# A change to a kernel

A Trainium2 kernel in raw Bass. Each change is traced through the code before it is run; then its result is given, and at the end why.

## The inputs

From the reference program:

~~~python
kernel_name = 'mk_cond_resid_d4_seqx_r4_1ca3c1'
~~~

The reference program's inputs, by name, type and shape:

~~~text
x: float32 [32, 64, 1024]
itok_B_0_15: int32 [32]
itok_B_2_6: int32 [32]
itok_B_78_3631: int32 [32]
itok_B_0_31: int32 [32]
L0_cond_weights: float32 [16, 64, 64]
L1_cond_W_gate: float32 [2752, 1024]
L1_cond_W_up: float32 [2752, 1024]
L1_cond_W_down: float32 [1024, 2752]
L1_cond_A_gate: float32 [1, 16, 16, 1024]
L1_cond_B_gate: float32 [1, 16, 2752, 16]
L1_cond_A_up: float32 [1, 16, 16, 1024]
L1_cond_B_up: float32 [1, 16, 2752, 16]
L1_cond_A_down: float32 [1, 16, 16, 2752]
L1_cond_B_down: float32 [1, 16, 1024, 16]
L2_cond_log_dt: float32 [64]
L2_cond_C: float32 [64, 64, 2]
L2_cond_log_A_real: float32 [64, 64]
L2_cond_A_imag: float32 [64, 64]
L2_cond_D: float32 [64]
L3_cond_weights: float32 [32, 64, 64]
L3_cond_biases: float32 [32, 1, 64]
~~~

## The kernel

This version passes the check below. Parts that the changes do not touch are left out, as marked.

~~~python
from contextlib import ExitStack
import concourse.bass as bass
import numpy as np
from concourse import mybir
ALU = mybir.AluOpType
ACT = mybir.ActivationFunctionType
F32 = mybir.dt.float32
F32R = mybir.dt.float32r
I32 = mybir.dt.int32
P = 128
B, C, T = 32, 64, 1024
F, RANK = 2752, 16
NCOND, NLORA, NSUBJ = 16, 16, 32
NST = 64
NCH = 4
CB = B // NCH
TOK = CB * C
KB = T // P
PAIRS = B // 2
CP = CB // 2
FULL = F // P
# ... lines 22 to 39 stand in the diff
def build(nc, x, cond, lora, length, subj, w0, wgu, wd, agu, ad, bgu, bd, log_dt, c_ri, log_ar, a_im,
          d_skip, w3, bias, out):
    ctx = ExitStack()
    with ctx:
        def sem(name):
            return ctx.enter_context(nc.semaphore(name))
        def dram(name, shape):
# ... lines 47 to 54 stand in the diff
        def place(at, items):
            tiles = []
            for name, shape, dt in items:
                tiles.append(nc.alloc_sbuf_tensor_at(name, shape, dt, offset=at))
# ... lines 59 to 77 stand in the diff
        (ex_x, ex_k, ex_r, ex_p, ex_t, ex_i), at = place(at, [
            (n, [P, 2, C], I32 if n == "ex_i" else F32) for n in "ex_x ex_k ex_r ex_p ex_t ex_i".split()])
        s |= {"dt_": ex_x[:, 0, :], "ea": ex_x[:, 1, :]}
        (jj, ph, drow, last, dexp, vv, ve, uu, ue, ux, rr, ksb, kzero), _ = place(at, [
            ("jj", [P, LS], F32), ("ph", [P, 1], F32), ("drow", [1, C], F32),
            ("last", [1, LS], F32), ("dexp", [1, C, LS], F32),
# ... lines 84 to 93 stand in the diff
        par_in = sem("par_in")
        consts = sem("consts")
        w0_in = sem("w0_in")
        w0_ready = sem("w0_ready")
# ... lines 98 to 103 stand in the diff
        l0_lo = sem("l0_lo")
        raw_in = [sem(f"raw_in{i}") for i in range(2)]
        hi_done = [sem(f"hi_done{i}") for i in range(2)]
        lo_done = [sem(f"lo_done{i}") for i in range(2)]
        unit_done = [sem(f"unit_done{i}") for i in range(2)]
        t_step = sem("t_step")
        t_ready = sem("t_ready")
        silu_done = sem("silu_done")
        mul_done = sem("mul_done")
        act_hi_done = sem("act_hi_done")
        act_done = sem("act_done")
# ... lines 115 to 121 stand in the diff
        x1_in = sem("x1_in")
        toep_in = [sem(f"toep_in{i}") for i in range(TRING)]
        ug_ready = sem("ug_ready")
# ... lines 125 to 133 left out
        CREDIT_CONV, CREDIT_Y, CREDIT_X1 = TRING, 2, 2
# ... lines 135 to 137 left out
        xr = x.rearrange("(c q p) t -> c p q t", c=NCH, q=CP)
        outr = out.rearrange("(n p) t -> n p t", p=P)
        def split_views(u):
# ... lines 141 to 157 stand in the diff
                for q in range(CP):
                    if not (isinstance(c, int) and c == 0):
                        sp.wait_ge(l0_done, (c - 1) * CP + q + 1)
                    sp.dma_start(xn[:, q, :], xr[c, :, q, :]).then_inc(x_in[q], 16)
            def load_unit(c, u, parts):
                i = u % 2
                sp.wait_ge(lo_done[i], nth(c, u))
                for dst, src in parts:
                    sp.dma_start(dst, src).then_inc(raw_in[i], 16)
# ... lines 167 to 173 stand in the diff
                                      agu_of[c, :, u * n + g * n // 2:u * n + (g + 1) * n // 2])
                                     for g in range(2)])
                with sp.Fori(0, FULL) as f:
# ... lines 177 to 187 stand in the diff
                    dst = flat(u % 2, 0, CB * w).rearrange("p (b w) -> p b w", w=w)
                    load_unit(c, u, [(dst[:, b:b + CB // 2, :],
                                      ad_of[c, :, b:b + CB // 2, k0 * RANK:k1 * RANK])
# ... lines 191 to 221 stand in the diff
            for i in range(2):
                sp.wait_ge(out_stored[i], 16 * PAIRS // 2)
        @block.gpsimd
        def _(pool):
            pool.dma_start(ids[0:1, 0, :], cond).then_inc(ids_in, 16)
            pool.dma_start(ids[0:1, 1, :], lora).then_inc(ids_in, 16)
            pool.dma_start(ids[0:1, 2, :], subj).then_inc(ids_in, 16)
            made = [0]
            def const(ins):
                ins.then_inc(consts, 1)
                made[0] += 1
                pool.wait_ge(consts, made[0])
            def select(tile, op, fill, base, pattern, m):
                const(pool.affine_select(out=tile, in_=tile, compare_op=op, fill=fill, base=base,
                                         pattern=pattern, channel_multiplier=m))
# ... lines 237 to 240 left out
            const(pool.memset(last[:, :], 0.0))
            const(pool.memset(last[0:1, LS - 1:LS], 1.0))
            const(pool.memset(dexp[:, :, :], 0.0))
# ... lines 244 to 289 stand in the diff
                    pool.wait_ge(conv_done, g * URING + (j + 1 - URING + CREDIT_CONV))
                    pool.tensor_copy(ug[:, j, :, :].rearrange("p l (c b) -> p l c b", c=NCH),
                                     x1h[:, :, :, :, g * URING + j]).then_inc(ug_ready, 1)
        @block.scalar
        def _(act):
            def load(dst, src):
                act.dma_start(dst, src).then_inc(par_in, 16)
# ... lines 297 to 299 left out
            for g in range(2):
                rows = slice(64 * g, 64 * g + 64)
# ... lines 302 to 321 left out
            act.dma_start(k_dram[:, T:KROW], kzero[:, :]).then_inc(k_stored, 16)
            act.dma_start(k_dram[:, 0:T].rearrange("h (a j) -> a h j", j=LS), ksb[:, :, :]).then_inc(k_stored, 16)
            def hi(c, u):
                i = u % 2
# ... lines 326 to 335 stand in the diff
                for q in range(CP):
                    act.wait_ge(l0_done, c * CP + q + 1)
                    b = L0B + 2 * (q % 2)
                    act.activation(xhi[:, :, q * P:(q + 1) * P],
                                   ps[:, b:b + 2, :].rearrange("p b (k m) -> p (b k) m", m=P),
                                   ACT.Copy).then_inc(l0_hi, 1)
                with act.Fori(0, FULL) as f:
# ... lines 343 to 349 stand in the diff
                    act.activation(silu[:, :], ps[:, GATE, :], ACT.Silu).then_inc(silu_done, 1)
                u = 2 + GU - 1
                hi(c, u)
                hi(c, u + 1)
                act.wait_ge(unit_done[0], nth(c, u) + 1)
                act.wait_ge(mul_done, c * FB + FULL + 1)
                act.activation(silu[0:REST, :], ps[0:REST, GATE, :], ACT.Silu).then_inc(silu_done, 1)
# ... lines 357 to 362 stand in the diff
                hi(c, U_DOWN + 1)
                with act.Fori(0, KB // 2 - 1) as h:
                    for par in range(2):
                        for i in range(2):
# ... lines 367 to 379 stand in the diff
                    act.wait_ge(conv_done, g * TRING + (j + 1))
                    act.activation(toep[:, j, :], rtoep[:, j, ::-1], ACT.Copy).then_inc(toep_ready, 1)
            for n in range(PAIRS):
# ... lines 383 to 386 left out
                act.activation(x2n[:, n % 2, :], ps[:, b:b + 2, :].rearrange("p a t -> p (a t)"),
                               ACT.Copy).then_inc(x2n_ready, 1)
        @block.tensor
        def _(pe):
            def products(bank, w, nblk, r_hi, r_lo, start, stop, first=0):
                for k in range(first, first + nblk):
                    for n, (wt, r) in enumerate(((whi, r_hi), (whi, r_lo), (wlo, r_hi))):
                        ins = pe.matmul(bank, wt[:, w, k, :], r(k), start=start and k == first and n == 0,
                                        stop=stop and k == first + nblk - 1 and n == 2)
                return ins
            pe.wait_ge(kg, KG_UV)
            per_bank = 512 // LS
            for h in range(C):
# ... lines 400 to 403 left out
                ins = pe.matmul(ps[0:LS, h // per_bank, hb * LS:(hb + 1) * LS], uu[:, h, :], vv[:, h, :],
                                start=False, stop=hb == per_bank - 1)
            ins.then_inc(kg, 1)
            pe.wait_ge(w0_ready, 1)
            with pe.Fori(0, NCH) as c:
                pe.wait_ge(x1_ready, c * KB + CREDIT_X1)
                for q in range(CP):
                    pe.wait_ge(x_in[q], c * 16 + 16)
                    if q >= 2:
                        pe.wait_ge(l0_lo, c * CP + q - 1)
                    b = L0B + 2 * (q % 2)
# ... lines 415 to 421 stand in the diff
                    pe.wait_ge(l0_lo, c * CP + 2 * u + 2)
                    pe.wait_ge(lo_done[u], nth(c, u) + 1)
                    t0 = u * TOK // 2
                    products(ps[:, DOWN + u, 0:TOK // 2], u, KB, lambda k: xhi[:, k, t0:t0 + TOK // 2],
                             lambda k: xlo[:, k, t0:t0 + TOK // 2], True, True).then_inc(unit_done[u], 1)
                def x_hi(k):
# ... lines 428 to 436 stand in the diff
                    pe.wait_ge(lo_done[0], nth(c, 2) + f + 1)
                    products(ps[:, GATE, :], 0, KB, x_hi, x_lo, True, False)
                    pe.wait_ge(t_ready, c * 5 + 5)
                    lora_b(ps[:, GATE, :], 0, KB, 0).then_inc(unit_done[0], 1)
                    pe.wait_ge(mul_done, c * FB + f + 1)
                    pe.wait_ge(lo_done[1], nth(c, 2) + f + 1)
                    products(ps[:, UP, :], 1, KB, x_hi, x_lo, True, False)
                    lora_b(ps[:, UP, :], 1, KB, 1).then_inc(unit_done[1], 1)
                u = 2 + GU - 1
# ... lines 446 to 477 stand in the diff
                    pe.wait_ge(toep_ready, h + (1 + TRING))
                    pe.wait_ge(ug_ready, h + 1)
                    pe.wait_ge(y_done, h + (1 + CREDIT_Y - 2))
                    y = ps[:, j % 2, 0:KB * B]
                    u = ug[:, j % URING, :, :].rearrange("p l b -> p (l b)")
                    for d in range(KB):
                        ins = pe.matmul(y[:, d * B:], toep[:, j, d * P:(d + 1) * P], u[:, 0:(KB - d) * B],
                                        start=d == 0, stop=d == KB - 1)
                    ins.then_inc(conv_done, 1)
            pe.wait_ge(x2_done, C + CREDIT_Y)
            pe.wait_ge(w3_ready, 1)
            def turn(n):
                if n >= 2:
                    pe.wait_ge(x2n_ready, n - 1)
                for k in range(KB):
                    ins = pe.transpose(ps[:, 2 * (n % 2) + k // 4, (k % 4) * P:(k % 4) * P + P],
                                       x1s[:, n // CP, k, (n % CP) * P:(n % CP) * P + P], ident[:, :])
                ins.then_inc(turned, 1)
            turn(0)
            for n in range(PAIRS):
                if n + 1 < PAIRS:
                    turn(n + 1)
                pe.wait_ge(x2n_ready, n + 1)
# ... lines 501 to 507 stand in the diff
        def _(dve):
            for i in range(2):
                dve.sem_inc(lo_done[i], 1)
                dve.sem_inc(unit_done[i], 1)
                dve.sem_inc(x1_stored[i], 16)
            dve.sem_inc(silu_done, 1)
            dve.sem_inc(mul_done, 1)
            dve.sem_inc(act_done, 1)
            dve.sem_inc(t_ready, 1)
            dve.sem_inc(x2_done, CREDIT_Y)
            dve.sem_inc(x1_ready, CREDIT_X1)
            dve.sem_inc(conv_done, CREDIT_CONV)
            dve.sem_inc(toep_ready, TRING)
            dve.sem_inc(y_done, CREDIT_Y)
            step = [0]
            def did(ins):
                ins.then_inc(kg, 1)
# ... lines 525 to 643 left out
            after()
            did(tt(uu[:, :, :], uu[:, :, :], ux[:, :, :], ALU.add))
# ... lines 646 to 707 stand in the diff
                    dve.wait_ge(l0_hi, c * CP + q + 1)
                    b = L0B + 2 * (q % 2)
                    sl = slice(q * P, (q + 1) * P)
# ... lines 711 to 730 stand in the diff
                            gate_up(c, f - 1, full, ps[:, UP, :])
                u = 2 + GU - 1
                lo(c, u)
                dve.wait_ge(unit_done[1], nth(c, u - 1) + 1)
                gate_up(c, FULL - 1, full, ps[:, UP, :])
                lo(c, u + 1)
                lo(c, u + 2)
                gate_up(c, FULL, slice(0, REST), ps[REST:P, GATE, :])
# ... lines 739 to 768 stand in the diff
                    h = g * 2 + j
                    dve.wait_ge(conv_done, h + (1 + CREDIT_CONV))
# ... lines 771 to 775 left out
                    tt(xh, xh, yv[:, j, :, :].rearrange("p l (c b) -> p l c b", c=NCH),
                       ALU.add).then_inc(x2_done, 1)
            for n in range(PAIRS):
# ... lines 779 to 781 left out
                ts(ostage[:, n % 2, :], ps[:, 4 + 2 * (n % 2):6 + 2 * (n % 2), :].rearrange("p a t -> p (a t)"),
                   bcol[:, n:n + 1], None, ALU.add).then_inc(out_ready, 1)
def blocks(a, n):
    return a.reshape(n, P, -1).transpose(1, 0, 2)
def kernel(x, itok_B_0_15, itok_B_2_6, itok_B_78_3631, itok_B_0_31, L0_cond_weights, L1_cond_W_gate,
# ... lines 787 to 792 left out
    cut = FULL * P
# ... lines 794 to 798 left out
    wgu = w.reshape(KB, P, GU, P).transpose(2, 1, 0, 3)
    bg = n(L1_cond_B_gate)[0].transpose(0, 2, 1).reshape(NLORA * RANK, F)
# ... lines 801 to 815 stand in the diff
        "w0": n(L0_cond_weights), "wgu": wgu, "wd": wd, "agu": agu, "ad": ad, "bgu": bgu, "bd": bd,
        "log_dt": n(L2_cond_log_dt), "c_ri": n(L2_cond_C).transpose(2, 1, 0), "log_ar": n(L2_cond_log_A_real).T,
# ... lines 818 to 828 left out
~~~

## The check

Each version is built for the chip and then run in the instruction-level simulator with its race detector on. The run must end, and the outputs must be finite and agree with the reference within bounds. A version can fail by a data race, a semaphore race, a deadlock, NaN or inf, wrong values, a read of memory that it has not written, or a refusal by the build. The simulator fills memory that was never written with NaN and refuses most reads of bytes that still belong to an earlier tile.

## Change 1, to the kernel above

~~~diff
--- before.py
+++ after.py
@@ -22,18 +22,20 @@
 REST = F - FULL * P
 FB = FULL + 1
 GU = 2 * FULL + 1
-HALF = FB // 2
+D0 = 12
+HB = CB // 2
+HT = TOK // 2
 AD_UNITS = ((0, 8), (8, 15), (15, 22))
 UNITS = 2 + GU + len(AD_UNITS) + 2 * KB
 U_DOWN = 2 + GU + len(AD_UNITS)
 US = UNITS // 2
-assert REST * 2 == P and UNITS % 2 == 0 and U_DOWN % 2 == 0 and TOK == 512
+assert REST * 2 == P and HB * RANK * 2 == P and UNITS % 2 == 0 and U_DOWN % 2 == 0 and TOK == 512
 LS = 32
 KROW = T + P
 TRING, URING = 4, 4
 ROUND = 1.5 * 2.0 ** 23
 LN2_HI, LN2_LO = 0.693359375, -2.12194440e-4
-CONSTS_KERNEL, CONSTS = 6, 19
+CONSTS_KERNEL, CONSTS = 6, 16
 KG_TH, KG_EXP, KG_SIN = 17, 24, 42
 KG_UV = 83
 TWO_PI = 6.283185
@@ -47,8 +49,8 @@
             return nc.dram_tensor(name, shape, F32).ap()
         agu_of = dram("agu_of_batches", (NCH, P, CB * 2 * KB * RANK))
         ad_of = dram("ad_of_batches", (NCH, P, CB, FB * RANK))
-        bgu_of = dram("bgu_of_batches", (NCH, P, (GU + 1) * P))
-        bd_of = dram("bd_of_batches", (NCH, P, T))
+        bgu_of = dram("bgu_of_batches", (NCH, P, GU + 1, 2, P))
+        bd_of = dram("bd_of_batches", (NCH, P, KB, 2, P))
         x1_dram = dram("x1_dram", (NCH, P, KB, TOK))
         k_dram = dram("k_dram", (C, KROW))
         base = (nc.sbuf_base + 63) // 64 * 64
@@ -59,19 +61,25 @@
                 at += (int(np.prod(shape[1:])) * 4 + 63) // 64 * 64
             assert at <= nc.sbuf_usable_end, (at, nc.sbuf_usable_end)
             return tiles, at
-        (ids, ident, w0bd, mask4, mask8, len_i, len_f), at = place(base, [
-            ("ids", [1, 4, B], I32), ("ident", [P, P], F32), ("w0bd", [P, PAIRS, P], F32),
-            ("mask4", [P, CB // 2], F32), ("mask8", [P, CB], F32),
-            ("len_i", [P, B], I32), ("len_f", [P, B], F32)])
+        (ids, ident, wbd, mask4, len_i, len_f, mask, bcol, ug), at = place(base, [
+            ("ids", [1, 4, B], I32), ("ident", [P, P], F32), ("wbd", [P, PAIRS, P], F32),
+            ("mask4", [P, HB], F32),
+            ("len_i", [P, B], I32), ("len_f", [P, B], F32),
+            ("mask", [P, KB, B], F32), ("bcol", [P, PAIRS], F32), ("ug", [P, URING, KB, B], F32)])
         stage_base = at
-        (xn, xhi, xlo, raw, whi, wlo, t_hi, t_lo, t32, silu, act32, x1out), at = place(stage_base, [
-            ("xn", [P, CP, T], F32), ("xhi", [P, KB, TOK], F32R), ("xlo", [P, KB, TOK], F32R),
+        (xn,), at = place(stage_base, [("xn", [P, CP, T], F32)])
+        (t32, silu, act32, x1out, spare), at = place(at, [
+            ("t32", [P, TOK], F32), ("silu", [P, TOK], F32), ("act32", [P, TOK], F32),
+            ("x1out", [P, 2, TOK], F32), ("spare", [P, KB - 5, TOK], F32)])
+        (xlo, xhi), raw_base = place(at, [("xlo", [P, KB, TOK], F32R), ("xhi", [P, KB, TOK], F32R)])
+        (x1s,), end = place(stage_base, [("x1s", [P, NCH, KB, TOK], F32)])
+        assert end == raw_base
+        (raw, whi, wlo, t_hl), at = place(raw_base, [
             ("raw", [P, 2, 12, P], F32), ("whi", [P, 2, 12, P], F32R), ("wlo", [P, 2, 12, P], F32R),
-            ("t_hi", [P, 2, TOK], F32R), ("t_lo", [P, 2, TOK], F32R), ("t32", [P, TOK], F32),
-            ("silu", [P, TOK], F32), ("act32", [P, TOK], F32), ("x1out", [P, 2, TOK], F32)])
+            ("t_hl", [P, 2, 2, HT], F32R)])
         act_base = at
         (act_hi, act_lo), at = place(act_base, [
-            ("act_hi", [P, FB, TOK], F32R), ("act_lo", [P, FB, TOK], F32R)])
+            ("act_hi", [P, FB, TOK], F32R), ("act_lo", [P, FULL, TOK], F32R)])
         small = "aim cre cim adt w1 w2 adt32 wc tmp th s1 c1 sh em er ei n2 qr qi cr ci al be".split()
         sm, at = place(act_base, [("s4_" + n, [P, C], F32) for n in small])
         s = dict(zip(small, sm))
@@ -84,10 +92,10 @@
             ("vv", [P, C, LS], F32), ("ve", [P, C, LS], F32), ("uu", [P, C, LS], F32),
             ("ue", [P, C, LS], F32), ("ux", [P, C, LS], F32), ("rr", [P, C, LS], F32),
             ("ksb", [LS, C, LS], F32), ("kzero", [C, P], F32)])
-        (rtoep, toep, mask, yv, ug, bcol, w3bd, x2n, ostage, x1s), _ = place(stage_base, [
-            ("rtoep", [P, TRING, T], F32), ("toep", [P, TRING, T], F32), ("mask", [P, KB, B], F32), ("yv", [P, 2, KB, B], F32),
-            ("ug", [P, URING, KB, B], F32), ("bcol", [P, PAIRS], F32), ("w3bd", [P, PAIRS, P], F32),
-            ("x2n", [P, 2, T], F32), ("ostage", [P, 2, T], F32), ("x1s", [P, NCH, KB, TOK], F32)])
+        (rtoep, toep, yv, x2n, ostage), _ = place(raw_base, [
+            ("rtoep", [P, TRING, T], F32), ("toep", [P, TRING, T], F32), ("yv", [P, 2, KB, B], F32),
+            ("x2n", [P, 2, T], F32), ("ostage", [P, 2, T], F32)])
+        RAW_TILES = 2 * 12 * P // T
         ps = ctx.enter_context(nc.psum_tensor("ps", [P, 8, 512], F32))
         GATE, UP, DOWN, TDB, L0B = 0, 1, 2, 6, 4
         ids_in = sem("ids_in")
@@ -98,6 +106,7 @@
         gathered = sem("gathered")
         kg = sem("kernel_step")
         k_stored = sem("k_stored")
+        silu_table = sem("silu_table")
         x_in = [sem(f"x_in{q}") for q in range(CP)]
         l0_done = sem("l0_done")
         l0_hi = sem("l0_hi")
@@ -115,7 +124,6 @@
         res_step = sem("res_step")
         x1_ready = sem("x1_ready")
         x1_stored = [sem(f"x1_stored{i}") for i in range(2)]
-        conv_init = sem("conv_init")
         mask_ready = sem("mask_ready")
         w3_in = sem("w3_in")
         w3_ready = sem("w3_ready")
@@ -141,17 +149,18 @@
             i = u % 2
             if u < 2:
                 r = raw[:, i, 0:KB, :].rearrange("p a b -> p (a b)").rearrange(
-                    "p (b g k r) -> p g b k r", b=CB // 2, g=2, r=RANK)
-                return [(r[:, g], lambda t, g=g: t[:, i, 0:KB, :].rearrange(
-                    "p k (g b r) -> p g b k r", g=2, r=RANK)[:, g]) for g in range(2)]
+                    "p (b g k r) -> p g b k r", b=HB, g=2, r=RANK)
+                v = [t[:, i, 0:KB, :].rearrange("p k (g b r) -> p g b k r", g=2, r=RANK) for t in (whi, wlo)]
+                return [(r[:, g], v[0][:, g], v[1][:, g]) for g in range(2)]
             if U_DOWN > u >= 2 + GU:
                 k0, k1 = AD_UNITS[u - 2 - GU]
                 n = k1 - k0
                 r = raw[:, i, 0:n, :].rearrange("p a b -> p (a b)").rearrange(
-                    "p (b k r) -> p b k r", b=CB, r=RANK)
-                return [(r, lambda t: t[:, i, 0:n, :].rearrange("p k (b r) -> p b k r", r=RANK))]
-            n = KB + 2 if u == 1 + GU else KB + 1 if u < U_DOWN else HALF + u % 2
-            return [(raw[:, i, 0:n, :], lambda t: t[:, i, 0:n, :])]
+                    "p (f b k r) -> p f b k r", f=2, b=HB, r=RANK)
+                v = [t[:, i, 0:n, :].rearrange("p k (s b r) -> p s b k r", s=2, r=RANK) for t in (whi, wlo)]
+                return [(r[:, f], v[f][:, 0], v[f][:, 1]) for f in range(2)]
+            n = KB + 4 if u == 1 + GU else KB + 2 if u < U_DOWN else D0
+            return [(raw[:, i, 0:n, :], whi[:, i, 0:n, :], wlo[:, i, 0:n, :])]
         @block.sync
         def _(sp):
             def load_x(c):
@@ -167,7 +176,7 @@
             def flat(i, a, b):
                 return raw[:, i, :, :].rearrange("p a b -> p (a b)")[:, a:b]
             def chunk(c, last):
-                sp.wait_ge(gathered, (c * CB + CB) * 16 * 4)
+                sp.wait_ge(gathered, (c * CB + CB) * 16 * 6)
                 n = CB // 2 * 2 * KB * RANK
                 for u in range(2):
                     load_unit(c, u, [(flat(u, g * n // 2, (g + 1) * n // 2),
@@ -177,11 +186,12 @@
                     for g in range(2):
                         sp.wait_ge(lo_done[g], nth(c, 2) + f)
                         sp.dma_start(raw[:, g, 0:KB, :], wgu[2 * f + g]).then_inc(raw_in[g], 16)
-                        sp.dma_start(raw[:, g, KB, :],
-                                     bgu_of[c, :, bass.ds((2 * f + g) * P, P)]).then_inc(raw_in[g], 16)
+                        sp.dma_start(raw[:, g, KB:KB + 2, :], bgu_of[c, :, bass.ds(2 * f + g, 1)].rearrange(
+                            "p o f m -> p (o f) m")).then_inc(raw_in[g], 16)
                 u = 2 + GU - 1
                 load_unit(c, u, [(raw[:, 0, 0:KB, :], wgu[GU - 1]),
-                                 (flat(0, KB * P, (KB + 2) * P), bgu_of[c, :, (GU - 1) * P:(GU + 1) * P])])
+                                 (raw[:, 0, KB:KB + 4, :],
+                                  bgu_of[c, :, GU - 1:GU + 1].rearrange("p o f m -> p (o f) m"))])
                 for n, (k0, k1) in enumerate(AD_UNITS):
                     u = 2 + GU + n
                     w = (k1 - k0) * RANK
@@ -191,31 +201,58 @@
                                      for b in (0, CB // 2)])
                 if not last:
                     load_x(c + 1)
-                with sp.Fori(0, KB) as lb:
+                else:
+                    sp.wait_ge(l0_done, NCH * CP)
+                    for i in range(2):
+                        sp.wait_ge(x1_stored[i], 16 + 16 * (NCH - 1) * KB // 2)
+                    sp.dma_start(x1s[:, 0, :, :], x1_dram[0]).then_inc(x1_in, 16)
+                def load_down(lb):
                     for i in range(2):
                         sp.wait_ge(lo_done[i], nth(c, U_DOWN) + lb)
                         if i == 0:
-                            sp.dma_start(raw[:, 0, 0:6, :], wd[lb, 0, :, 0:6, :]).then_inc(raw_in[0], 16)
-                            sp.dma_start(raw[:, 0, 6:HALF, :], wd[lb, 0, :, 6:HALF, :]).then_inc(raw_in[0], 16)
+                            for k in (0, D0 // 2):
+                                sp.dma_start(raw[:, 0, k:k + D0 // 2, :],
+                                             wd[lb, :, k:k + D0 // 2, :]).then_inc(raw_in[0], 16)
                         else:
-                            sp.dma_start(raw[:, 1, 0:HALF, :], wd[lb, 1]).then_inc(raw_in[1], 16)
-                            sp.dma_start(raw[:, 1, HALF, :],
-                                         bd_of[c, :, bass.ds(lb * P, P)]).then_inc(raw_in[1], 16)
+                            sp.dma_start(raw[:, 1, 0:FB - D0, :], wd[lb, :, D0:FB, :]).then_inc(raw_in[1], 16)
+                            sp.dma_start(raw[:, 1, FB - D0:D0, :], bd_of[c, :, bass.ds(lb, 1)].rearrange(
+                                "p o f m -> p (o f) m")).then_inc(raw_in[1], 16)
+                if not last:
+                    with sp.Fori(0, KB) as lb:
+                        load_down(lb)
+                    return
+                for lb in range(2):
+                    load_down(lb)
+                sp.wait_ge(t_ready, 1 + NCH * 5)
+                sp.wait_ge(act_done, 1 + NCH * FB)
+                sp.dma_start(x1s[:, 1, :, :], x1_dram[1]).then_inc(x1_in, 16)
+                with sp.Fori(2, KB) as lb:
+                    load_down(lb)
             load_x(0)
             with sp.Fori(0, NCH - 1) as c:
                 chunk(c, False)
             chunk(NCH - 1, True)
-            sp.wait_ge(unit_done[1], NCH * US + 1)
+            def load_x1(k0, k1):
+                sp.wait_ge(x1_ready, CREDIT_X1 + (NCH - 1) * KB + k1)
+                sp.dma_start(x1s[:, 2, k0:k1, :], x1_dram[2, :, k0:k1, :]).then_inc(x1_in, 16)
+            kt = bass.AP(k_dram.tensor, 0, [[KROW, C], [1, P], [1, T]])
+            def load_toep(h, j):
+                sp.dma_start(rtoep[:, j, :], kt[h]).then_inc(toep_in[j], 16)
+            load_x1(0, KB - 2)
+            load_x1(KB - 2, KB - 1)
+            sp.wait_ge(k_stored, 32)
             for i in range(2):
-                sp.wait_ge(x1_stored[i], 16 + 16 * NCH * KB // 2)
-            for c in range(NCH):
-                sp.dma_start(x1s[:, c, :, :], x1_dram[c]).then_inc(x1_in, 16)
-            sp.wait_ge(k_stored, 32)
-            kt = bass.AP(k_dram.tensor, 0, [[KROW, C], [1, P], [1, T]])
-            with sp.Fori(0, C // TRING) as g:
+                sp.wait_ge(lo_done[i], 1 + NCH * US)
+            for j in range(RAW_TILES):
+                load_toep(j, j)
+            load_x1(KB - 1, KB)
+            sp.wait_ge(unit_done[1], 1 + NCH * US)
+            for j in range(RAW_TILES, TRING):
+                load_toep(j, j)
+            with sp.Fori(1, C // TRING) as g:
                 for j in range(TRING):
                     sp.wait_ge(toep_ready, g * TRING + (j + 1))
-                    sp.dma_start(rtoep[:, j, :], kt[g * TRING + j]).then_inc(toep_in[j], 16)
+                    load_toep(g * TRING + j, j)
             for n in range(PAIRS):
                 sp.wait_ge(out_ready, n + 1)
                 sp.dma_start(outr[n], ostage[:, n % 2, :]).then_inc(out_stored[n % 2], 16)
@@ -244,46 +281,49 @@
             assert made[0] == CONSTS_KERNEL
             const(pool.memset(ident[:, :], 0.0))
             select(ident[:, :], ALU.not_equal, 1.0, 0, [[-1, P]], 1)
-            halves = [(mask4[64 * g:64 * g + 64, :], CB // 2) for g in range(2)]
-            for m, n in [(mask8[:, :], CB)] + halves:
+            for m in (mask4[0:64, :], mask4[64:P, :]):
                 const(pool.memset(m, 0.5))
-                select(m, ALU.is_ge, 0.0, 0, [[-RANK, n]], 1)
-                select(m, ALU.is_ge, 0.0, RANK - 1, [[RANK, n]], -1)
+                select(m, ALU.is_ge, 0.0, 0, [[-RANK, HB]], 1)
+                select(m, ALU.is_ge, 0.0, RANK - 1, [[RANK, HB]], -1)
             const(pool.memset(kzero[:, :], 0.0))
-            const(pool.memset(w0bd[:, :, :], 0.0))
+            const(pool.memset(wbd[:, :, :], 0.0))
             assert made[0] == CONSTS
             pool.wait_ge(ids_in, 48)
-            w0v = w0bd[:, :, :].rearrange("p n (g d) -> p n g d", g=2)
+            wv = wbd[:, :, :].rearrange("p n (g d) -> p n g d", g=2)
             with pool.Fori(0, PAIRS) as n:
                 for g in range(2):
                     k = pool.value_load(ids[0:1, 0, bass.ds(2 * n + g, 1)], min_val=0, max_val=NCOND - 1)
-                    pool.dma_start(w0v[64 * g:64 * g + 64, bass.ds(n, 1), g, :],
+                    pool.dma_start(wv[64 * g:64 * g + 64, bass.ds(n, 1), g, :],
                                    w0[bass.ds(k, 1)].rearrange("o c d -> c o d")).then_inc(w0_in, 16)
             with pool.Fori(0, NCH) as c:
-                with pool.Fori(0, CB) as b:
-                    k = pool.value_load(ids[0:1, 1, bass.ds(c * CB + b, 1)], min_val=0, max_val=NLORA - 1)
-                    wa = 2 * KB * RANK
-                    pool.dma_start(agu_of[c, :, bass.ds(b * wa, wa)], agu[k]).then_inc(gathered, 16)
-                    pool.dma_start(bgu_of[c, bass.ds(b * RANK, RANK), :], bgu[k]).then_inc(gathered, 16)
-                    pool.dma_start(ad_of[c, :, b, :], ad[k]).then_inc(gathered, 16)
-                    pool.dma_start(bd_of[c, bass.ds(b * RANK, RANK), :], bd[k]).then_inc(gathered, 16)
-                pool.wait_ge(gathered, (c * CB + CB) * 16 * 4)
-            pool.wait_ge(unit_done[1], NCH * US + 1)
-            for i in range(2):
-                pool.wait_ge(x1_stored[i], 16 + 16 * NCH * KB // 2)
-            pool.memset(w3bd[:, :, :], 0.0).then_inc(conv_init, 1)
+                for half in range(2):
+                    with pool.Fori(0, HB) as b:
+                        k = pool.value_load(ids[0:1, 1, bass.ds(c * CB + b + half * HB, 1)], min_val=0,
+                                            max_val=NLORA - 1)
+                        wa = 2 * KB * RANK
+                        pool.dma_start(agu_of[c, :, bass.ds((b + half * HB) * wa, wa)],
+                                       agu[k]).then_inc(gathered, 16)
+                        pool.dma_start(ad_of[c, :, b + half * HB, :], ad[k]).then_inc(gathered, 16)
+                        for twice in range(2):
+                            rows = bass.ds(b * RANK + twice * HB * RANK, RANK)
+                            pool.dma_start(bgu_of[c, rows, :, half, :], bgu[k]).then_inc(gathered, 16)
+                            pool.dma_start(bd_of[c, rows, :, half, :], bd[k]).then_inc(gathered, 16)
+                pool.wait_ge(gathered, (c * CB + CB) * 16 * 6)
             pool.iota(mask[:, :, :], pattern=[[P, KB], [0, B]], base=0, channel_multiplier=1,
                       allow_small_or_imprecise_dtypes=True).then_inc(mask_ready, 1)
-            pool.wait_ge(conv_init, 1)
-            w3v = w3bd[:, :, :].rearrange("p n (g d) -> p n g d", g=2)
+            pool.wait_ge(l0_done, NCH * CP)
             with pool.Fori(0, PAIRS) as n:
                 for g in range(2):
                     k = pool.value_load(ids[0:1, 2, bass.ds(2 * n + g, 1)], min_val=0, max_val=NSUBJ - 1)
-                    pool.dma_start(w3v[64 * g:64 * g + 64, bass.ds(n, 1), g, :],
+                    pool.dma_start(wv[64 * g:64 * g + 64, bass.ds(n, 1), g, :],
                                    w3[bass.ds(k, 1)].rearrange("o c d -> c o d")).then_inc(w3_in, 16)
                     pool.dma_start(bcol[64 * g:64 * g + 64, bass.ds(n, 1)],
                                    bias[bass.ds(k, 1), :].rearrange("o d -> d o")).then_inc(w3_in, 16)
-            pool.wait_ge(x1_in, 16 * NCH)
+            pool.wait_ge(w3_in, 2 * 16 * B)
+            pool.tensor_tensor(wbd[:, :, :], wbd[:, :, :], ident[:, :].unsqueeze(1).to_broadcast([P, PAIRS, P]),
+                               ALU.add).then_inc(w3_ready, 1)
+            pool.wait_ge(x1_in, 16 * 5)
+            pool.wait_ge(x1_ready, CREDIT_X1 + NCH * KB)
             x1h = x1s[:, :, :, :].rearrange("p c l (b h) -> p l c b h", h=C)
             with pool.Fori(0, C // URING) as g:
                 for j in range(URING):
@@ -326,10 +366,12 @@
                 n = nth(c, u)
                 act.wait_ge(raw_in[i], n * 32)
                 act.wait_ge(unit_done[i], n)
-                for r, w in split_views(u):
-                    ins = act.activation(w(whi), r, ACT.Copy)
+                for r, w_hi, _ in split_views(u):
+                    ins = act.activation(w_hi, r, ACT.Copy)
                 ins.then_inc(hi_done[i], 1)
-            with act.Fori(0, NCH) as c:
+            act.activation(silu[0:1, 0:1], drow[0:1, 0:1], ACT.Silu).then_inc(silu_table, 1)
+            act.wait_ge(silu_table, 1)
+            def chunk(c, last):
                 hi(c, 0)
                 hi(c, 1)
                 act.wait_ge(x1_ready, c * KB + CREDIT_X1)
@@ -343,7 +385,7 @@
                     for g in range(2):
                         act.wait_ge(raw_in[g], (nth(c, 2) + f) * 32)
                         act.wait_ge(unit_done[g], nth(c, 2) + f)
-                        act.activation(whi[:, g, 0:KB + 1, :], raw[:, g, 0:KB + 1, :],
+                        act.activation(whi[:, g, 0:KB + 2, :], raw[:, g, 0:KB + 2, :],
                                        ACT.Copy).then_inc(hi_done[g], 1)
                     act.wait_ge(unit_done[0], nth(c, 2) + f + 1)
                     act.wait_ge(mul_done, c * FB + f + 1)
@@ -357,6 +399,8 @@
                 hi(c, u + 2)
                 hi(c, u + 3)
                 def store(lb, par):
+                    if last:
+                        return
                     act.wait_ge(x1_ready, c * KB + lb + (1 + CREDIT_X1))
                     act.dma_start(x1_dram[c, :, lb, :], x1out[:, par, :]).then_inc(x1_stored[par], 16)
                 hi(c, U_DOWN)
@@ -367,13 +411,16 @@
                             n = nth(c, U_DOWN) + h * 2 + (par + 1)
                             act.wait_ge(raw_in[i], n * 32)
                             act.wait_ge(unit_done[i], n)
-                            act.activation(whi[:, i, 0:HALF + i, :], raw[:, i, 0:HALF + i, :],
-                                           ACT.Copy).then_inc(hi_done[i], 1)
+                            act.activation(whi[:, i, :, :], raw[:, i, :, :], ACT.Copy).then_inc(hi_done[i], 1)
                         store(h * 2 + par, par)
                 hi(c, UNITS - 2)
                 hi(c, UNITS - 1)
                 store(KB - 2, 0)
                 store(KB - 1, 1)
+            with act.Fori(0, NCH - 1) as c:
+                chunk(c, False)
+            chunk(NCH - 1, True)
+            act.wait_ge(unit_done[1], 1 + NCH * US)
             with act.Fori(0, C // TRING) as g:
                 for j in range(TRING):
                     act.wait_ge(toep_in[j], g * 16 + 16)
@@ -415,7 +462,7 @@
                     for k in range(KB):
                         ins = pe.matmul(ps[:, b + k // 4, (k % 4) * P:(k % 4) * P + P],
                                         xn[:, q, k * P:(k + 1) * P],
-                                        w0bd[:, bass.ds(c * CP + q, 1), :].rearrange("p o d -> p (o d)"),
+                                        wbd[:, bass.ds(c * CP + q, 1), :].rearrange("p o d -> p (o d)"),
                                         start=True, stop=True)
                     ins.then_inc(l0_done, 1)
                 for u in range(2):
@@ -428,9 +475,11 @@
                     return xhi[:, k, :]
                 def x_lo(k):
                     return xlo[:, k, :]
-                def lora_b(bank, w, k, g, cols=slice(0, P)):
-                    for n, (wt, t) in enumerate(((whi, t_hi), (whi, t_lo), (wlo, t_hi))):
-                        ins = pe.matmul(bank, wt[:, w, k, cols], t[:, g, :], start=False, stop=n == 2)
+                def lora_b(bank, w, k, g, stop=True):
+                    for half in range(2):
+                        for n, wt in enumerate((whi, wlo)):
+                            ins = pe.matmul(bank[:, half * HT:half * HT + HT], wt[:, w, k + half, :],
+                                            t_hl[:, g, half, :], start=False, stop=stop and half == 1 and n == 1)
                     return ins
                 with pe.Fori(0, FULL) as f:
                     pe.wait_ge(silu_done, c * FB + f + 1)
@@ -446,32 +495,37 @@
                 pe.wait_ge(silu_done, c * FB + FULL + 1)
                 pe.wait_ge(lo_done[0], nth(c, u) + 1)
                 products(ps[:, GATE, :], 0, KB, x_hi, x_lo, True, False)
-                lora_rest = ((whi, t_hi), (whi, t_lo), (wlo, t_hi))
-                for n, (wt, t) in enumerate(lora_rest):
-                    pe.matmul(ps[:, GATE, :], wt[:, 0, KB, :], t[:, 0, :], start=False, stop=False)
-                for n, (wt, t) in enumerate(lora_rest):
-                    ins = pe.matmul(ps[:, GATE, :], wt[:, 0, KB + 1, :], t[:, 1, :], start=False, stop=n == 2)
-                ins.then_inc(unit_done[0], 1)
+                lora_b(ps[:, GATE, :], 0, KB, 0, stop=False)
+                lora_b(ps[:, GATE, :], 0, KB + 2, 1).then_inc(unit_done[0], 1)
                 for n, (k0, k1) in enumerate(AD_UNITS):
                     u = 2 + GU + n
                     pe.wait_ge(act_done, c * FB + k1 + 1)
                     pe.wait_ge(lo_done[u % 2], nth(c, u) + 1)
-                    products(ps[:, TDB, :], u % 2, k1 - k0, lambda k: act_hi[:, k0 + k, :],
-                             lambda k: act_lo[:, k0 + k, :], n == 0,
-                             n == len(AD_UNITS) - 1).then_inc(unit_done[u % 2], 1)
+                    for k in range(k0, k1):
+                        for half in range(2):
+                            w = (whi, wlo)[half][:, u % 2, k - k0, :]
+                            cols = slice(half * HT, half * HT + HT)
+                            ins = pe.matmul(ps[:, TDB + half, 0:HT], w, act_hi[:, k, cols], start=k == 0,
+                                            stop=k == FULL)
+                            if k < FULL:
+                                pe.matmul(ps[0:P // 2, TDB + half, 0:HT], w[:, 0:P // 2], act_lo[:, k, cols],
+                                          start=False, stop=False)
+                    ins.then_inc(unit_done[u % 2], 1)
                 with pe.Fori(0, KB // 2) as h:
                     for par in range(2):
                         bank = ps[:, DOWN + par, :]
                         n = nth(c, U_DOWN) + h * 2 + par
                         pe.wait_ge(x1_ready, c * KB + h * 2 + (par + CREDIT_X1 - 1))
                         pe.wait_ge(lo_done[0], n + 1)
-                        products(bank, 0, HALF, lambda k: act_hi[:, k, :], lambda k: act_lo[:, k, :],
+                        products(bank, 0, D0, lambda k: act_hi[:, k, :], lambda k: act_lo[:, k, :],
                                  True, False).then_inc(unit_done[0], 1)
                         pe.wait_ge(lo_done[1], n + 1)
-                        products(bank, 1, HALF, lambda k: act_hi[:, HALF + k, :],
-                                 lambda k: act_lo[:, HALF + k, :], False, False)
+                        products(bank, 1, FULL - D0, lambda k: act_hi[:, D0 + k, :],
+                                 lambda k: act_lo[:, D0 + k, :], False, False)
+                        for wt in (whi, wlo):
+                            pe.matmul(bank, wt[:, 1, FULL - D0, :], act_hi[:, FULL, :], start=False, stop=False)
                         pe.wait_ge(t_ready, c * 5 + 6)
-                        lora_b(bank, 1, HALF, 0).then_inc(unit_done[1], 1)
+                        lora_b(bank, 1, FB - D0, 0).then_inc(unit_done[1], 1)
             with pe.Fori(0, C // TRING) as g:
                 for j in range(TRING):
                     h = g * TRING + j
@@ -501,7 +555,7 @@
                 if n >= 2:
                     pe.wait_ge(out_ready, n - 1)
                 for k in range(2):
-                    ins = pe.matmul(ps[:, 4 + 2 * (n % 2) + k, :], w3bd[:, n, :],
+                    ins = pe.matmul(ps[:, 4 + 2 * (n % 2) + k, :], wbd[:, n, :],
                                     x2n[:, n % 2, k * 512:(k + 1) * 512], start=True, stop=True)
                 ins.then_inc(l3_done, 1)
         @block.vector
@@ -646,62 +700,82 @@
             assert step[0] == KG_UV, step
             dve.wait_ge(consts, CONSTS)
             dve.wait_ge(w0_in, 16 * B)
-            tt(w0bd[:, :, :], w0bd[:, :, :], ident[:, :].unsqueeze(1).to_broadcast([P, PAIRS, P]),
+            tt(wbd[:, :, :], wbd[:, :, :], ident[:, :].unsqueeze(1).to_broadcast([P, PAIRS, P]),
                ALU.add).then_inc(w0_ready, 1)
-            dve.memset(t_hi[:, :, :].bitcast(F32), 0.0).then_inc(t_step, 1)
-            dve.memset(t_lo[:, :, :].bitcast(F32), 0.0).then_inc(t_step, 1)
             step[0] += 1
             after()
             did(dve.tensor_copy(ksb[:, :, :].rearrange("p h j -> p (h j)"),
                                 ps[0:LS, 0:4, :].rearrange("p a b -> p (a b)")))
             dve.wait_ge(k_stored, 32)
-            dve.memset(act_hi[REST:P, FB - 1, :].bitcast(F32), 0.0).then_inc(t_step, 1)
-            dve.memset(act_lo[REST:P, FB - 1, :].bitcast(F32), 0.0).then_inc(t_step, 1)
-            dve.wait_ge(t_step, 5)
             def f32(t):
                 return t.bitcast(F32)
             def lo(c, u):
                 i = u % 2
                 dve.wait_ge(hi_done[i], nth(c, u))
-                for r, w in split_views(u):
-                    ins = tt(w(wlo), r, f32(w(whi)), ALU.subtract)
+                for r, w_hi, w_lo in split_views(u):
+                    ins = tt(w_lo, r, f32(w_hi), ALU.subtract)
                 ins.then_inc(lo_done[i], 1)
-            TS0 = 5
+            TS0 = 1
             TSC = 10
-            def lora_t(c, piece, src, rows, cols, g, m, bats):
-                n = TS0 + 2 * piece
-                base_ = c * TSC
-                dve.wait_ge(t_ready, c * 5 + (piece + 1))
-                dst = t32[rows, cols].rearrange("p (b n) -> p b n", b=bats)
-                tt(dst, src.rearrange("p (b n) -> p b n", b=bats),
-                   m.unsqueeze(2).to_broadcast([src.shape[0], bats, C]), ALU.mult).then_inc(t_step, 1)
-                dve.wait_ge(t_step, base_ + n + 1)
-                dve.tensor_copy(t_hi[rows, g, cols], t32[rows, cols]).then_inc(t_step, 1)
-                dve.wait_ge(t_step, base_ + n + 2)
-                tt(t_lo[rows, g, cols], t32[rows, cols], f32(t_hi[rows, g, cols]),
-                   ALU.subtract).then_inc(t_ready, 1)
+            def lora_t_gate_up(c, u):
+                n = c * TSC + TS0 + 3 * u
+                dve.wait_ge(t_ready, c * 5 + 1)
+                cols = slice(u * HT, u * HT + HT)
+                tt(t32[:, cols].rearrange("p (b n) -> p b n", n=C),
+                   ps[:, DOWN + u, 0:HT].rearrange("p (b n) -> p b n", n=C),
+                   mask4[:, :].unsqueeze(2).to_broadcast([P, HB, C]), ALU.mult).then_inc(t_step, 1)
+                dve.wait_ge(t_step, n + 1)
+                for g in range(2):
+                    mine = slice(64 * g, 64 * g + 64)
+                    dve.tensor_copy(t_hl[mine, g, u, :], t32[mine, cols]).then_inc(t_step, 1)
+                for g in range(2):
+                    mine, other = slice(64 * g, 64 * g + 64), slice(64 - 64 * g, P - 64 * g)
+                    dve.wait_ge(t_step, n + 2 + g)
+                    tt(t_hl[other, g, u, :], t32[mine, cols], f32(t_hl[mine, g, u, :]),
+                       ALU.subtract).then_inc(t_ready, 1)
+            def lora_t_down(c):
+                n = c * TSC + TS0 + 6
+                top = t32[0:64, :]
+                halves = top.rearrange("p (f n) -> p f n", n=HT)
+                dve.wait_ge(t_ready, c * 5 + 5)
+                dve.tensor_copy(halves, ps[64:P, TDB:TDB + 2, 0:HT]).then_inc(t_step, 1)
+                dve.wait_ge(t_step, n + 1)
+                tt(halves, halves, ps[0:64, TDB:TDB + 2, 0:HT], ALU.add).then_inc(t_step, 1)
+                dve.wait_ge(t_step, n + 2)
+                by_batch = top.rearrange("p (f b n) -> p f b n", f=2, n=C)
+                tt(by_batch, by_batch, mask4[0:64, :].unsqueeze(1).unsqueeze(3).to_broadcast([64, 2, HB, C]),
+                   ALU.mult).then_inc(t_step, 1)
+                dve.wait_ge(t_step, n + 3)
+                dve.tensor_copy(t_hl[0:64, 0, :, :], halves).then_inc(t_step, 1)
+                dve.wait_ge(t_step, n + 4)
+                tt(t_hl[64:P, 0, :, :], halves, f32(t_hl[0:64, 0, :, :]), ALU.subtract).then_inc(t_ready, 1)
+            full = slice(0, P)
             def gate_up(c, f, rows, up):
                 n = c * FB + f
                 dve.wait_ge(silu_done, n + 2)
                 dve.wait_ge(act_done, n + 1)
                 tt(act32[rows, :], silu[rows, :], up, ALU.mult).then_inc(mul_done, 1)
                 dve.wait_ge(mul_done, n + 2)
-                a_hi = act_hi[rows, bass.ds(f, 1), :].rearrange("p o t -> p (o t)")
-                a_lo = act_lo[rows, bass.ds(f, 1), :].rearrange("p o t -> p (o t)")
+                if rows == full:
+                    a_hi, a_lo = (t[:, bass.ds(f, 1), :].rearrange("p o t -> p (o t)") for t in (act_hi, act_lo))
+                else:
+                    a_hi, a_lo = act_hi[rows, FULL, :], act_hi[REST:P, FULL, :]
                 dve.tensor_copy(a_hi, act32[rows, :]).then_inc(act_hi_done, 1)
                 dve.wait_ge(act_hi_done, n + 1)
                 tt(a_lo, act32[rows, :], f32(a_hi), ALU.subtract).then_inc(act_done, 1)
-            def residual(c, lb, par, free):
+            def residual(c, lb, par, last):
                 dve.wait_ge(unit_done[1], nth(c, U_DOWN + 1) + lb + 1)
-                dve.wait_ge(x1_stored[par], free)
-                o = x1out[:, par, :]
+                if last:
+                    o = x1s[:, NCH - 1, bass.ds(lb, 1), :].rearrange("p o t -> p (o t)")
+                else:
+                    dve.wait_ge(x1_stored[par], c * (KB // 2 * 16) + (lb - par) * 8 + 16)
+                    o = x1out[:, par, :]
                 tt(o, ps[:, DOWN + par, :], f32(xhi[:, bass.ds(lb, 1), :]).rearrange("p o t -> p (o t)"),
                    ALU.add).then_inc(res_step, 1)
                 dve.wait_ge(res_step, c * KB + lb + 1)
                 tt(o, o, f32(xlo[:, bass.ds(lb, 1), :]).rearrange("p o t -> p (o t)"),
                    ALU.add).then_inc(x1_ready, 1)
-            full = slice(0, P)
-            with dve.Fori(0, NCH) as c:
+            def chunk(c, last):
                 lo(c, 0)
                 lo(c, 1)
                 for q in range(CP):
@@ -711,20 +785,14 @@
                     tt(xlo[:, :, sl], ps[:, b:b + 2, :].rearrange("p b (k m) -> p (b k) m", m=P),
                        f32(xhi[:, :, sl]), ALU.subtract).then_inc(l0_lo, 1)
                 lo(c, 2)
-                piece = 0
                 for u in range(2):
                     dve.wait_ge(unit_done[u], nth(c, u) + 1)
-                    for g in range(2):
-                        rows = slice(64 * u, 64 * u + 64)
-                        cols = slice(u * TOK // 2, (u + 1) * TOK // 2)
-                        lora_t(c, piece, ps[64 * g:64 * g + 64, DOWN + u, 0:TOK // 2], rows, cols, g,
-                               mask4[64 * g:64 * g + 64, :], CB // 2)
-                        piece += 1
+                    lora_t_gate_up(c, u)
                 lo(c, 3)
                 with dve.Fori(1, FULL) as f:
                     for g in range(2):
                         dve.wait_ge(hi_done[g], nth(c, 2) + f)
-                        tt(wlo[:, g, 0:KB + 1, :], raw[:, g, 0:KB + 1, :], f32(whi[:, g, 0:KB + 1, :]),
+                        tt(wlo[:, g, 0:KB + 2, :], raw[:, g, 0:KB + 2, :], f32(whi[:, g, 0:KB + 2, :]),
                            ALU.subtract).then_inc(lo_done[g], 1)
                         if g == 0:
                             dve.wait_ge(unit_done[1], nth(c, 2) + f)
@@ -739,30 +807,30 @@
                 lo(c, u + 3)
                 lo(c, U_DOWN)
                 dve.wait_ge(unit_done[1], nth(c, U_DOWN - 1) + 1)
-                lora_t(c, 4, ps[:, TDB, :], full, slice(0, TOK), 0, mask8[:, :], CB)
+                lora_t_down(c)
                 lo(c, U_DOWN + 1)
                 with dve.Fori(0, KB // 2 - 1) as h:
                     for par in range(2):
                         lb = h * 2 + par
                         for i in range(2):
                             dve.wait_ge(hi_done[i], nth(c, U_DOWN) + lb + 1)
-                            tt(wlo[:, i, 0:HALF + i, :], raw[:, i, 0:HALF + i, :],
-                               f32(whi[:, i, 0:HALF + i, :]), ALU.subtract).then_inc(lo_done[i], 1)
+                            tt(wlo[:, i, :, :], raw[:, i, :, :], f32(whi[:, i, :, :]), ALU.subtract).then_inc(lo_done[i], 1)
                             if i == 0:
-                                residual(c, lb, par, (c * (KB // 2) + h) * 16 + 16)
+                                residual(c, lb, par, last)
                 for lb in (KB - 2, KB - 1):
                     if lb == KB - 2:
                         lo(c, U_DOWN + 2 * (KB - 1))
-                    residual(c, lb, lb % 2, (c * (KB // 2) + lb // 2) * 16 + 16)
+                    residual(c, lb, lb % 2, last)
                     if lb == KB - 2:
                         lo(c, U_DOWN + 2 * (KB - 1) + 1)
+            with dve.Fori(0, NCH - 1) as c:
+                chunk(c, False)
             dve.wait_ge(mask_ready, 1)
-            dve.wait_ge(w3_in, 2 * 16 * B)
-            tt(w3bd[:, :, :], w3bd[:, :, :], ident[:, :].unsqueeze(1).to_broadcast([P, PAIRS, P]),
-               ALU.add).then_inc(w3_ready, 1)
             tt(mask[:, :, :], mask[:, :, :], len_f[:, :].unsqueeze(1).to_broadcast([P, KB, B]),
                ALU.is_lt).then_inc(mask_ready, 1)
+            chunk(NCH - 1, True)
             dve.wait_ge(mask_ready, 2)
+            dve.wait_ge(x1_in, 16 * 5)
             x1h = x1s[:, :, :, :].rearrange("p c l (b h) -> p l c b h", h=C)
             with dve.Fori(0, C // 2) as g:
                 for j in range(2):
@@ -801,15 +869,16 @@
     bu = n(L1_cond_B_up)[0].transpose(0, 2, 1).reshape(NLORA * RANK, F)
     zero = np.zeros((NLORA * RANK, REST), np.float32)
     bgu = np.concatenate([gate_up_blocks(bg, bu, 0).reshape(NLORA * RANK, -1), bg[:, cut:], zero, zero,
-                          bu[:, cut:]], 1).reshape(NLORA, RANK, (GU + 1) * P)
+                          bu[:, cut:]], 1).reshape(NLORA, RANK, GU + 1, P)
     a = np.stack([n(L1_cond_A_gate)[0], n(L1_cond_A_up)[0]], 1)
     agu = a.reshape(NLORA, 2, RANK, KB, P).transpose(0, 4, 1, 3, 2).reshape(NLORA, P, -1)
-    pad = FB * P - F
-    ad = np.pad(n(L1_cond_A_down)[0], ((0, 0), (0, 0), (0, pad)))
+    ad = n(L1_cond_A_down)[0]
+    ad = np.concatenate([ad, ad[:, :, cut:]], 2)
     ad = ad.reshape(NLORA, RANK, FB, P).transpose(0, 3, 2, 1).reshape(NLORA, P, -1)
-    wd = np.pad(n(L1_cond_W_down).T, ((0, pad), (0, 0)))
-    wd = wd.reshape(2, HALF, P, KB, P).transpose(3, 0, 2, 1, 4)
-    bd = n(L1_cond_B_down)[0].transpose(0, 2, 1)
+    wd = n(L1_cond_W_down).T
+    wd = np.concatenate([wd, wd[cut:]], 0)
+    wd = wd.reshape(FB, P, KB, P).transpose(2, 1, 0, 3)
+    bd = n(L1_cond_B_down)[0].transpose(0, 2, 1).reshape(NLORA, RANK, KB, P)
     arrays = {
         "x": n(x).reshape(B * C, T), "cond": n(itok_B_0_15).reshape(1, B), "lora": n(itok_B_2_6).reshape(1, B),
         "length": n(itok_B_78_3631), "subj": n(itok_B_0_31).reshape(1, B),
~~~

### Trace

1. Hunks in order.
- Constants: HALF is replaced by D0=12, HB=4, HT=256; CONSTS 19→16.
- DRAM scratch: bgu_of and bd_of gain a half axis.
- SBUF: mask, bcol, ug and one wbd move to the permanent area. x1s overlays xn, t32..spare, xlo and xhi. rtoep, toep, yv, x2n and ostage overlay raw, whi, wlo, t_hl and part of act_hi. act_lo loses block 21.
- Semaphores: silu_table added, conv_init removed.
- split_views returns triples; the AD units put hi and lo columns side by side, batches 0-3 in whi and 4-7 in wlo.
- SP: peeled last chunk, early x1s and rtoep loads.
- Pool: two half gathers, rows written twice, w3 into wbd, the ident add.
- ACT: Silu preload, chunk split, no stores in the last chunk.
- PE: new lora_b, AD loop over banks 6 and 7, down split 12/9/1.
- DVE: lora_t_gate_up, lora_t_down, residual in place, mask moved.
- Host: last 64 rows of ad and wd duplicated.

2. Space. B=32, so CB=8, CP=4, TOK=512. xn 16 KiB + (2+2+2+4+6) KiB + xlo 16 + xhi 16 = 64 KiB, equal to x1s [4,8,512] fp32, so `assert end == raw_base` holds. Permanent bytes: 512+512+8192+64+128+128+1024+64+4096=14720. Then 64+40 KiB, act_hi 44 and act_lo 42: total 209280 bytes. The Trainium skill's SBUF page gives 208 KiB = 212992 after the scratch, leaving 3712 for `nc.sbuf_base`, whose value is not printed. No overflow is shown.

3. Constants. ident memset and select 2, two mask halves of 3 each 6, kzero, wbd: 10, plus 6 = 16. That matches.

4. Gathers. Per batch: agu, ad, and two each of bgu and bd = 6 DMAs, 96 counts. SP and pool both wait (c*8+8)*96, and the pool does so before the next c. No later batch can fill the count.

5. Is t_hl fully written, now that its memsets are gone? For g=0 hi goes to rows 0:64 and lo to 64:128; for g=1 the reverse; u=0,1 cover both halves. The B rows are duplicated, so whi and wlo against t_hl give all products. t_step per chunk: 3+3+4=10=TSC. TS0=1 fits the one unseen increment, since the old wait for 5 had four visible memsets. t_ready: 1+4+1 gives 6 in chunk 0 and 21 at the end.

6. The block FULL. act_hi rows 0:64 hold hi, 64:128 lo (`act_hi[REST:P, FULL, :]`), against duplicated ad and wd rows. All rows are written, so the removed memset leaves no hole. D units: slot 0 has 12 blocks; slot 1 has 10 from wd plus 2 from bd. The full `whi[:, i, :, :]` is loaded.

7. Overlays. x1s[0] over xn waits l0_done 16 and x1_stored 16+192=208 (1 credit + 12 stores of 16 per parity). x1s[1] over t32, silu, act32, x1out waits t_ready 21 and act_done 89. x1s[2] over xlo waits x1_ready 26+k1, that is, after the residual that read it. x1s[3] is xhi in place; PE has finished reading xhi. rtoep 0..2 fill exactly raw's 12 KiB and wait lo_done 129 on both slots; rtoep 3 in whi waits unit_done[1] 129, as does ACT before toep. x1_in gets 5 DMAs, and 80 is the total.

8. wbd. The pool waits `l0_done, NCH * CP`, overwrites the diagonal blocks, waits w3_in 1024, adds ident, raises w3_ready. DVE lost its w3_in wait, and reads bcol after l3_done, behind PE's w3_ready wait: closed transitively.

9. PSUM. The AD outputs use banks 6 and 7, both also L0 banks. In chunk c PE has waited l0_lo for q=3 before; in chunk c+1 PE waits x1_ready for the whole previous chunk, after lora_t_down. `start=k == 0` covers all 128 rows of each bank. Values are sound.

10. AD completion. Lines: `ins = pe.matmul(ps[:, TDB + half, 0:HT], w, act_hi[:, k, cols], ...)`, then `if k < FULL: pe.matmul(ps[0:P // 2, TDB + half, 0:HT], w[:, 0:P // 2], act_lo[:, k, cols], ...)`, and after the loops `ins.then_inc(unit_done[u % 2], 1)`. The second matmul is not assigned to ins. Does the increment cover the last read of the weights? For unit 47 the last k is 21=FULL, with no second matmul: covered. For unit 45 the last k is 7 and a matmul reading wlo[:,1,7,0:64] comes after the increment. For unit 46 the last k is 14 and a matmul reading wlo[:,0,6,0:64] comes after it.

11. Unit 45's tail: the next writers in slot 1 are hi(47) and lo(47), with n=7, so indices 0..6. Index 7 is not touched. The next after that is unit 49, behind unit 47's unit_done. No overlap.

12. Unit 46's tail: the next unit in slot 0 is 48. In chunk 0 ACT waits `unit_done[0], n` with n=nth(0,48)=25, which unit 46's increment meets; it writes whi[:,0,0:12] and raises hi_done[0]. DVE's `lo(c, U_DOWN)` waits only hi_done[0] ≥25 and writes wlo[:,0,0:12,:], which includes index 6, columns 0:64. Could another wait cover the tail? SP's load of unit 48 waits lo_done[0], a DVE count. lo(47) before it on DVE needs hi_done[1] and unit 45's unit_done[1]. The wait `unit_done[1], nth(c, U_DOWN - 1) + 1` stands after lo(c, U_DOWN). Nothing includes the tail.

13. PE's order starts and completes MATMULs in program order (TensorE page), but that makes the tail complete after the counted matmul, not before it. An engine's increment fires at the completion of its own instruction, so it promises nothing for the next one. The ACT pass of 1536 elements makes the overlap unlikely in time, yet no semaphore orders it. This occurs in each chunk.

14. Forecast. Counts, overlays, masks and the algebra close. The one open access is the act_lo matmul of k=14, half 1, reading wlo slot 0 against DVE's write for unit 48. A detector that asks for an ordering chain should report it as a data race. A pass remains possible if it judges by actual overlap in time.

Verdict before the run: it fails with a data race (chance of passing: 30 in 100).

### Result

The version failed with a data race.

~~~text
RaceCondition: Single-core race (core 0)
WRITE(wlo_69) without proper synchronization with prior op READ(wlo_69) which is PE instruction #1416, but this WRITE is only synchronized with PE instructions through #1415.
Prior Instruction I-1786 :  PE Matmult out=[dt.float32@ps_set+3584:[[4096, 64], [1, 256]]] in=[dt.float32r@act_lo_72_set+7424:[[10752, 128], [1, 256]], dt.float32r@wlo_69_set+768:[[3072, 128], [1, 64]]] start_tensor_calc=False stop_tensor_calc=False tile_size=(128, 64) tile_position=(0, 0) 
Current Instruction I-2559 : DVE TensorTensor wait:S[hi_done0]>=R[DVE_tmp_2556] out=[dt.float32r@wlo_69_set:[[3072, 128], [1, 1536]]] in=[dt.float32@raw_67_set:[[3072, 128], [1, 1536]], dt.float32@whi_68_set:[[3072, 128], [1, 1536]]] op=AluOpType.subtract  update:S[lo_done0]++1
  F
~~~

## Trying a fix

Step 12 found it: PE #1416 is unit 46's k=14, half 1 matmul, reading `wlo_69` at 768 (block 6) and `act_lo` at 7424; DVE I-2559 is unit 48's write, ordered only through #1415. The increment must sit on the last matmul, for unit 45 too.

~~~diff
--- before.py
+++ after.py
@@ -509,6 +509,6 @@
                                             stop=k == FULL)
                             if k < FULL:
-                                pe.matmul(ps[0:P // 2, TDB + half, 0:HT], w[:, 0:P // 2], act_lo[:, k, cols],
-                                          start=False, stop=False)
+                                ins = pe.matmul(ps[0:P // 2, TDB + half, 0:HT], w[:, 0:P // 2], act_lo[:, k, cols],
+                                                start=False, stop=False)
                     ins.then_inc(unit_done[u % 2], 1)
                 with pe.Fori(0, KB // 2) as h:
~~~

With the second matmul assigned to `ins`, units 45 and 46 raise `unit_done` on their true last matmul; unit 47 still ends on the `act_hi` matmul of block FULL. ACT's wait then covers the tail, and `hi_done[0]` carries that to DVE. No count, address or value changes. The remaining risk is a fault in the late overlays or the final bounds that the race hid; the recounted waits make that less likely than a pass. Chance of passing: 77 in 100.

The patched version passed the check.

The run confirms that moving the increment to the `act_lo` matmul removes the reported race and lets the later overlays and values pass; it was not run on a chip. The patch cures the fault. "for unit 45 too" asks more than the code needs: by step 11, block 7 waits behind unit 47. Moving DVE's wait on `U_DOWN - 1` ahead of `lo(c, U_DOWN)` would also order the write.

## Why change 1 failed

The rule that decides the case comes from the Trainium skill's PSUM page: an increment attached to an engine instruction fires when that instruction completes, so it promises nothing for the next one. Before the change, `products` returned its last matmul, and the increment hung on that.

On a chip the tail follows at once, while ACT must first pass 1536 elements, about 1.3 µs by the ScalarE page. Nothing enforces that order, so harm is unlikely but not excluded (not run).

The trace in hindsight. Steps 10 and 12 decided it: step 10 found the uncounted matmul, and step 12 followed its tail to the next writer, the reported pair. Step 11's clearance of unit 45 agrees with the code. The result settles step 14's doubt: the checker wants an ordering chain, not overlap in time. The patched version's pass supports the closures of steps 4 to 9 in the simulator. Step 2 rested on the unprinted value of `nc.sbuf_base`, step 5 on one unseen `t_step` increment, and step 8 on an `l3_done` wait in left-out lines.

To carry over. When the instructions around an increment are rewritten, find on every final trip, conditional instructions included, which accesses are issued after the instruction that carries the increment. For each of them, find the next access to the same bytes that conflicts with it, and check that a later count or another wait orders the two; if none does, moving the increment to cover the access is one cure, and a wait on a later count ahead of the conflicting access is another.
